# Preparation of the integer FFN weights: cast, high and low split, and wide-weight count redistributed over the engines

A Trainium2 kernel in raw Bass, reviewed for correctness before it was run.

## The reference

~~~python
import numpy as np
import jax
import jax.numpy as jnp
def _softmax(x, axis=-1):
    return jax.nn.softmax(x, axis=axis)
def _gelu(x):
    return jax.nn.gelu(x, approximate=True)
def _silu(x):
    return jax.nn.silu(x)
def _sigmoid(x):
    return jax.nn.sigmoid(x)
def _layernorm(x, axis=-1, eps=1e-05):
    m = jnp.mean(x, axis=axis, keepdims=True)
    v = jnp.var(x, axis=axis, keepdims=True)
    return (x - m) / jnp.sqrt(v + eps)
def _scatter_add(tgt, idx, src, axis=0):
    return tgt.at[idx].add(src)
def _segment_sum(src, seg, n):
    return jax.ops.segment_sum(src, seg, n)
kernel_name = 'mk_seq_postln_d1_jaxref_r4_234f24'
def setup_inputs(seed: int=0):
    np.random.seed(seed)
    _w = jnp.asarray
    def _L0_attn_setup():
        import jax, jax.numpy as jnp
        import numpy as np
        D_MODEL = 256
        NUM_HEADS = 4
        KEY_DIM = 256
        VALUE_DIM = 512
        HEAD_QK = KEY_DIM // NUM_HEADS
        HEAD_V = VALUE_DIM // NUM_HEADS
        EPS = 1e-05
        CHUNK = 64
        ROPE_BASE = 10000.0
        def apply_rotary(q, k):
            n, d = (q.shape[1], q.shape[-1])
            inv_freq = 1.0 / ROPE_BASE ** (jnp.arange(0, d, 2, dtype=jnp.float32) / d)
            t = jnp.arange(n, dtype=jnp.float32)
            freqs = jnp.outer(t, inv_freq)
            cos = jnp.cos(freqs)[None, :, None, :]
            sin = jnp.sin(freqs)[None, :, None, :]
            def rot(x):
                x1, x2 = jnp.split(x, 2, axis=-1)
                return jnp.concatenate([x1 * cos - x2 * sin, x2 * cos + x1 * sin], axis=-1)
            return (rot(q), rot(k))
        def chunk_retention(q, k, v, gamma, chunk=CHUNK):
            B, H, N, dk = q.shape
            dv = v.shape[-1]
            NC = N // chunk
            qc = jnp.moveaxis(q.reshape(B, H, NC, chunk, dk), 2, 0)
            kc = jnp.moveaxis(k.reshape(B, H, NC, chunk, dk), 2, 0)
            vc = jnp.moveaxis(v.reshape(B, H, NC, chunk, dv), 2, 0)
            idx = jnp.arange(chunk)
            rel = idx[:, None] - idx[None, :]
            D = jnp.where(rel >= 0, gamma[:, None, None] ** rel, 0.0)
            cross_q = (gamma[:, None] ** (idx + 1))[None, :, :, None]
            cross_k = (gamma[:, None] ** (chunk - 1 - idx))[None, :, :, None]
            gC = (gamma ** chunk)[None, :, None, None]
            def step(S, qkv):
                qb, kb, vb = qkv
                attn = jnp.einsum('bhid,bhjd->bhij', qb, kb) * D[None]
                o_intra = jnp.einsum('bhij,bhjd->bhid', attn, vb)
                o_inter = jnp.einsum('bhid,bhde->bhie', qb * cross_q, S)
                S_new = gC * S + jnp.einsum('bhjd,bhje->bhde', kb * cross_k, vb)
                return (S_new, o_intra + o_inter)
            S0 = jnp.zeros((B, H, dk, dv), dtype=q.dtype)
            _, o = jax.lax.scan(step, S0, (qc, kc, vc))
            return jnp.moveaxis(o, 0, 2).reshape(B, H, N, dv)
        def rmsnorm(x, w):
            var = jnp.mean(x * x, axis=-1, keepdims=True)
            return x * jax.lax.rsqrt(var + EPS) * w
        key = jax.random.key(seed)
        ks = jax.random.split(key, 7)
        B, N = (2, 1024)
        s = 0.02
        return {'x': jax.random.normal(ks[0], (B, N, D_MODEL), dtype=jnp.float32), 'Wq': jax.random.normal(ks[1], (D_MODEL, D_MODEL), dtype=jnp.float32) * s, 'Wk': jax.random.normal(ks[2], (D_MODEL, D_MODEL), dtype=jnp.float32) * s, 'Wv': jax.random.normal(ks[3], (D_MODEL, VALUE_DIM), dtype=jnp.float32) * s, 'Wg': jax.random.normal(ks[4], (D_MODEL, VALUE_DIM), dtype=jnp.float32) * s, 'Wo': jax.random.normal(ks[5], (VALUE_DIM, D_MODEL), dtype=jnp.float32) * s, 'gn_weight': jnp.ones((HEAD_V,), dtype=jnp.float32)}
    _L0_attn_in = _L0_attn_setup()
    def _L0_ffn_setup():
        import jax, jax.numpy as jnp
        import numpy as np
        DIM = 256
        HIDDEN = 768
        SCALE = 1.0 / 127.0
        def _dequant(w_int, dtype):
            return w_int.astype(dtype) * jnp.asarray(SCALE, dtype)
        key = jax.random.key(seed)
        k_x, k_g, k_u, k_d = jax.random.split(key, 4)
        x = jax.random.normal(k_x, (4, 512, DIM), dtype=jnp.float32)
        w_gate = jax.random.randint(k_g, (HIDDEN, DIM), -127, 128, dtype=jnp.int32)
        w_up = jax.random.randint(k_u, (HIDDEN, DIM), -127, 128, dtype=jnp.int32)
        w_down = jax.random.randint(k_d, (DIM, HIDDEN), -127, 128, dtype=jnp.int32)
        return {'x': x, 'w_gate': w_gate, 'w_up': w_up, 'w_down': w_down}
    _L0_ffn_in = _L0_ffn_setup()
    _d = {'L0_attn_x': _L0_attn_in['x'], 'L0_attn_Wq': _L0_attn_in['Wq'], 'L0_attn_Wk': _L0_attn_in['Wk'], 'L0_attn_Wv': _L0_attn_in['Wv'], 'L0_attn_Wg': _L0_attn_in['Wg'], 'L0_attn_Wo': _L0_attn_in['Wo'], 'L0_attn_gn_weight': _L0_attn_in['gn_weight'], 'L0_ffn_w_gate': _L0_ffn_in['w_gate'], 'L0_ffn_w_up': _L0_ffn_in['w_up'], 'L0_ffn_w_down': _L0_ffn_in['w_down']}
    _x0 = _d['L0_attn_x']
    _d['L0_attn_x'] = jax.random.normal(jax.random.fold_in(jax.random.key(seed), 1), (8, 512, 256), dtype=_x0.dtype)
    del _x0
    return _d
def reference(L0_attn_x, L0_attn_Wq, L0_attn_Wk, L0_attn_Wv, L0_attn_Wg, L0_attn_Wo, L0_attn_gn_weight, L0_ffn_w_gate, L0_ffn_w_up, L0_ffn_w_down):
    def _L0_attn_ref(x, Wq, Wk, Wv, Wg, Wo, gn_weight):
        import jax, jax.numpy as jnp
        import numpy as np
        D_MODEL = 256
        NUM_HEADS = 4
        KEY_DIM = 256
        VALUE_DIM = 512
        HEAD_QK = KEY_DIM // NUM_HEADS
        HEAD_V = VALUE_DIM // NUM_HEADS
        EPS = 1e-05
        CHUNK = 64
        ROPE_BASE = 10000.0
        def apply_rotary(q, k):
            n, d = (q.shape[1], q.shape[-1])
            inv_freq = 1.0 / ROPE_BASE ** (jnp.arange(0, d, 2, dtype=jnp.float32) / d)
            t = jnp.arange(n, dtype=jnp.float32)
            freqs = jnp.outer(t, inv_freq)
            cos = jnp.cos(freqs)[None, :, None, :]
            sin = jnp.sin(freqs)[None, :, None, :]
            def rot(x):
                x1, x2 = jnp.split(x, 2, axis=-1)
                return jnp.concatenate([x1 * cos - x2 * sin, x2 * cos + x1 * sin], axis=-1)
            return (rot(q), rot(k))
        def chunk_retention(q, k, v, gamma, chunk=CHUNK):
            B, H, N, dk = q.shape
            dv = v.shape[-1]
            NC = N // chunk
            qc = jnp.moveaxis(q.reshape(B, H, NC, chunk, dk), 2, 0)
            kc = jnp.moveaxis(k.reshape(B, H, NC, chunk, dk), 2, 0)
            vc = jnp.moveaxis(v.reshape(B, H, NC, chunk, dv), 2, 0)
            idx = jnp.arange(chunk)
            rel = idx[:, None] - idx[None, :]
            D = jnp.where(rel >= 0, gamma[:, None, None] ** rel, 0.0)
            cross_q = (gamma[:, None] ** (idx + 1))[None, :, :, None]
            cross_k = (gamma[:, None] ** (chunk - 1 - idx))[None, :, :, None]
            gC = (gamma ** chunk)[None, :, None, None]
            def step(S, qkv):
                qb, kb, vb = qkv
                attn = jnp.einsum('bhid,bhjd->bhij', qb, kb) * D[None]
                o_intra = jnp.einsum('bhij,bhjd->bhid', attn, vb)
                o_inter = jnp.einsum('bhid,bhde->bhie', qb * cross_q, S)
                S_new = gC * S + jnp.einsum('bhjd,bhje->bhde', kb * cross_k, vb)
                return (S_new, o_intra + o_inter)
            S0 = jnp.zeros((B, H, dk, dv), dtype=q.dtype)
            _, o = jax.lax.scan(step, S0, (qc, kc, vc))
            return jnp.moveaxis(o, 0, 2).reshape(B, H, N, dv)
        def rmsnorm(x, w):
            var = jnp.mean(x * x, axis=-1, keepdims=True)
            return x * jax.lax.rsqrt(var + EPS) * w
        B, N, _ = x.shape
        H = NUM_HEADS
        q1 = (x @ Wq).reshape(B, N, H, HEAD_QK)
        k1 = (x @ Wk).reshape(B, N, H, HEAD_QK)
        q1, k1 = apply_rotary(q1, k1)
        q = jnp.transpose(q1, (0, 2, 1, 3)) * HEAD_QK ** (-0.5)
        k = jnp.transpose(k1, (0, 2, 1, 3))
        v = jnp.transpose((x @ Wv).reshape(B, N, H, HEAD_V), (0, 2, 1, 3))
        gamma = 1.0 - jnp.exp2(-5.0 - jnp.arange(H, dtype=jnp.float32))
        o = chunk_retention(q, k, v, gamma)
        o = jnp.transpose(o, (0, 2, 1, 3))
        o = rmsnorm(o, gn_weight)
        g = jax.nn.silu(x @ Wg)
        o = o.reshape(B, N, VALUE_DIM) * g
        return o @ Wo
    def _L0_ffn_ref(x, w_gate, w_up, w_down):
        import jax, jax.numpy as jnp
        import numpy as np
        DIM = 256
        HIDDEN = 768
        SCALE = 1.0 / 127.0
        def _dequant(w_int, dtype):
            return w_int.astype(dtype) * jnp.asarray(SCALE, dtype)
        wg = _dequant(w_gate, x.dtype)
        wu = _dequant(w_up, x.dtype)
        wd = _dequant(w_down, x.dtype)
        gate = jnp.einsum('bsd,hd->bsh', x, wg)
        up = jnp.einsum('bsd,hd->bsh', x, wu)
        h = jax.nn.silu(gate) * up
        return jnp.einsum('bsh,dh->bsd', h, wd)
    x = L0_attn_x
    x = _layernorm(x + _L0_attn_ref(x, L0_attn_Wq, L0_attn_Wk, L0_attn_Wv, L0_attn_Wg, L0_attn_Wo, L0_attn_gn_weight), axis=-1)
    x = _layernorm(x + _L0_ffn_ref(x, L0_ffn_w_gate, L0_ffn_w_up, L0_ffn_w_down), axis=-1)
    return x
_drawn_inputs = setup_inputs
def setup_inputs(seed=0):
    import zlib
    import numpy as np
    out = dict(_drawn_inputs(seed))
    spreads = {'L0_attn_gn_weight': (1.0, 0.6)}
    factors = {}
    for name, (base, spread) in spreads.items():
        noise = np.random.default_rng([zlib.crc32(name.encode()), seed]).standard_normal(out[name].shape)
        drawn = base * np.exp(spread * noise) if base else spread * noise
        out[name] = jnp.asarray(drawn.astype(out[name].dtype))
    for name, factor in factors.items():
        out[name] = (out[name] * factor).astype(out[name].dtype)
    return out
~~~

## The kernel before

This version passed the check below.

~~~python
from contextlib import ExitStack
import numpy as np
import concourse.bass as bass
from concourse import mybir
F32 = mybir.dt.float32
F32R = mybir.dt.float32r
I32 = mybir.dt.int32
ALU = mybir.AluOpType
ACT = mybir.ActivationFunctionType
P = 128
D = 256
KD = D // P
H = 4
DK = 64
DV = 128
V = H * DV
HID = 768
HB = HID // P
SEQ = 512
TS = SEQ // P
EPS = 1e-5
ROPE_BASE = 10000.0
SCALE = float(np.float32(1.0 / 127.0))
X1T_LAG, DOWN_LAG = 3, 6
FFN_LAG = 4
def rope_tables():
    f32 = np.float32
    inv_freq = (f32(1.0) / np.power(f32(ROPE_BASE), np.arange(0, DK, 2, dtype=f32) / f32(DK))).astype(f32)
    angle = np.outer(np.arange(SEQ, dtype=f32), inv_freq).astype(f32)
    cos, sin = np.cos(angle).astype(np.float64), np.sin(angle).astype(np.float64)
    gamma = 1.0 - np.exp2(-5.0 - np.arange(H))
    steps = np.arange(SEQ) - SEQ // 2
    decay = np.stack([gamma ** steps[:, None] * DK ** -0.5, gamma ** -steps[:, None]], 1)
    wave = np.stack([np.stack([cos, cos], 1), np.stack([-sin, sin], 1)], 1)
    full = decay[:, None, :, :, None, None] * wave[:, :, None, None]
    full = full.reshape(TS, P, 2, 2 * H * DK).transpose(1, 0, 2, 3)
    return np.ascontiguousarray(full.astype(f32))
def build_block(nc, xT, x, w_proj, w_o, gn, w_ffn, w_down, rope, out):
    tokens = x.shape[0]
    NT = tokens // P
    NSEQ = NT // TS
    LAST = NT + DOWN_LAG
    FIRST_LOOP = 2
    with ExitStack() as ctx:
        def sb(name, shape, dt=F32):
            return ctx.enter_context(nc.sbuf_tensor(name, shape, dt))
        def bank(name):
            return ctx.enter_context(nc.psum_tensor(name, [P, 512], F32))
        def sem(name):
            return ctx.enter_context(nc.semaphore(name))
        wp_hi = sb("wp_hi", [P, 3, KD, 512], F32R)
        wp_lo = sb("wp_lo", [P, 3, KD, 512], F32R)
        wo_raw = sb("wo_raw", [P, H, D])
        wo_hi = sb("wo_hi", [P, H, D], F32R)
        wo_lo = sb("wo_lo", [P, H, D], F32R)
        gn_sb = sb("gn_sb", [P, 1])
        NF = KD * 2 * HID + HB * D
        wf_int = sb("wf_int", [P, NF], I32)
        wp_raw = wf_int[:, 0:3 * KD * 512].bitcast(F32).rearrange("p (c k n) -> p c k n", c=3, k=KD)
        wf_hi = sb("wf_hi", [P, NF], F32R)
        wf_lo = sb("wf_lo", [P, NF], F32R)
        rope_sb = sb("rope_sb", [P, TS, 2, 512])
        ident = sb("ident", [P, P])
        causal = sb("causal", [P, H, P])
        ones = sb("ones", [P, P])
        eps = sb("eps", [P, H])
        half_neg = sb("half_neg", [P, H])
        wide_rows = sb("wide_rows", [P, 1])
        wide_flag = sb("wide_flag", [P, 1], I32)
        def gate_up(w, k, kind, hb):
            at = (k * 2 + kind) * HID + hb * P
            return w[:, at:at + P]
        def down_w(w, hb):
            at = KD * 2 * HID + hb * D
            return w[:, at:at + D]
        xT_raw = sb("xT_raw", [P, 2, KD, 2 * P])
        xT_hi = sb("xT_hi", [P, 2, KD, 2 * P], F32R)
        xT_lo = sb("xT_lo", [P, 2, KD, 2 * P], F32R)
        x_sb = sb("x_sb", [P, 4, D])
        rot_c = sb("rot_c", [P, 512])
        rot_s = sb("rot_s", [P, 512])
        qk = sb("qk", [P, 2, 512])
        kT = sb("kT", [P, 2, 2, P])
        qT = sb("qT", [P, 2, 2, 2, P])
        v_sb = sb("v_sb", [P, 2, V])
        g_sb = sb("g_sb", [P, 2, V])
        attn = sb("attn", [P, 2, H, P])
        state = sb("state", [P, 2, DV])
        sq = sb("sq", [P, P])
        ms = sb("ms", [P, 2, H])
        ms_eps = sb("ms_eps", [P, 2, H])
        rms = sb("rms", [P, 2, H])
        y = sb("y", [P, V])
        yT_hi = sb("yT_hi", [P, V], F32R)
        yT_lo = sb("yT_lo", [P, V], F32R)
        z1 = sb("z1", [P, D])
        st1 = sb("st1", [P, 6])
        mv1 = sb("mv1", [P, 2])
        ve1 = sb("ve1", [P, 1])
        rs1 = sb("rs1", [P, 1])
        x1 = sb("x1", [P, 4, D])
        x1_late = sb("x1_late", [P, 4, D])
        x1T_hi = sb("x1T_hi", [P, 2, KD, 2 * P], F32R)
        x1T_lo = sb("x1T_lo", [P, 2, KD, 2 * P], F32R)
        act_g = sb("act_g", [P, 2, 2 * P])
        h_full = sb("h_full", [P, 2, 2 * P])
        h_hi = sb("h_hi", [P, 2, HB, 2 * P], F32R)
        h_lo = sb("h_lo", [P, 2, HB, 2 * P], F32R)
        z2 = sb("z2", [P, D])
        st2 = sb("st2", [P, 6])
        mv2 = sb("mv2", [P, 2])
        ve2 = sb("ve2", [P, 1])
        rs2 = sb("rs2", [P, 1])
        x2 = sb("x2", [P, 2, D])
        b_rows = [bank("b_rows0"), bank("b_rows1")]
        b_turn = bank("b_turn")
        b_score = bank("b_score")
        b_o = bank("b_o")
        b_state = bank("b_state")
        b_ffn = [bank("b_ffn0"), bank("b_ffn1")]
        wp_in = [sem(f"wp_in{c}") for c in range(3)]
        wo_in, wf_in, gn_in = sem("wo_in"), sem("wf_in"), sem("gn_in")
        rope_in = [sem(f"rope_in{t}") for t in range(TS)]
        xT_in = [sem(f"xT_in{r}") for r in range(2)]
        x_in = [sem(f"x_in{r}") for r in range(2)]
        consts = sem("consts")
        wp_high, wp_split = sem("wp_high"), sem("wp_split")
        wo_scaled, wo_high, wo_split = sem("wo_scaled"), sem("wo_high"), sem("wo_split")
        wf_cast, wf_high, wf_split = sem("wf_cast"), sem("wf_high"), sem("wf_split")
        wide_counted, wide_summed, wide_known = sem("wide_counted"), sem("wide_summed"), sem("wide_known")
        xT_high, xT_split = sem("xT_high"), sem("xT_split")
        qk_done, v_done, g_done = sem("qk_done"), sem("v_done"), sem("g_done")
        rot_parts, rotated = sem("rot_parts"), sem("rotated")
        qkT_done, qkT_copied = sem("qkT_done"), sem("qkT_copied")
        v_copied, g_gated = sem("v_copied"), sem("g_gated")
        scores_done, masked = sem("scores_done"), sem("masked")
        o_done, state_done, state_copied = sem("o_done"), sem("state_done"), sem("state_copied")
        squared, ms_ready, rms_ready, y_ready = sem("squared"), sem("ms_ready"), sem("rms_ready"), sem("y_ready")
        yT_done, yT_high, yT_split = sem("yT_done"), sem("yT_high"), sem("yT_split")
        wo_done, z1_ready, z1_stats, z1_moments = sem("wo_done"), sem("z1_ready"), sem("z1_stats"), sem("z1_moments")
        z1_var, z1_rstd, x1_ready = sem("z1_var"), sem("z1_rstd"), sem("x1_ready")
        x1T_done, x1T_high, x1T_split = sem("x1T_done"), sem("x1T_high"), sem("x1T_split")
        x1_kept = sem("x1_kept")
        ffn_done = [sem(f"ffn_done{j}") for j in range(3)]
        silu_done = [sem(f"silu_done{j}") for j in range(3)]
        h_ready = [sem(f"h_ready{j}") for j in range(3)]
        h_high = [sem(f"h_high{j}") for j in range(3)]
        h_split = [sem(f"h_split{j}") for j in range(3)]
        down_done, z2_ready, z2_stats, z2_moments = sem("down_done"), sem("z2_ready"), sem("z2_stats"), sem("z2_moments")
        z2_var, z2_rstd, x2_ready = sem("z2_var"), sem("z2_rstd"), sem("x2_ready")
        stored = [sem(f"stored{r}") for r in range(2)]
        def exists(n, lo=0):
            return not isinstance(n, int) or lo <= n < NT
        def is_slot(s, n):
            return isinstance(s, int) and s == n
        def ffn_slot(s):
            return not isinstance(s, int) or FFN_LAG <= s < NT + FFN_LAG
        def states_to(q, t):
            return 3 * q + min(t + 1, TS - 1)
        def row_bank(t, k):
            return b_rows[(5 * t + k) % 2]
        def walk(eng, slot, first=0, loop=True):
            for s in range(first, FIRST_LOOP * TS):
                slot(s, s // TS, s % TS)
            with eng.Fori(FIRST_LOOP, NSEQ) as q:
                for t in range(TS):
                    slot(TS * q + t, q, t)
            for s in range(NT, LAST):
                slot(s, s // TS, s % TS)
        def walk_to_last(eng, slot):
            for s in range(FIRST_LOOP * TS):
                slot(s, s // TS, s % TS, s + 2 < NT)
            with eng.Fori(FIRST_LOOP, NSEQ - 1) as q:
                for t in range(TS):
                    slot(TS * q + t, q, t, True)
            for s in range(TS * (NSEQ - 1), LAST):
                slot(s, s // TS, s % TS, s + 2 < NT)
        def back(q, t, lag):
            d = t - lag
            return q + d // TS, d % TS
        block = ctx.enter_context(nc.Block())
        @block.sync
        def _(sp):
            def load_xT(pair, ring):
                sp.dma_start(xT_raw[:, ring], xT[:, :, bass.ds(pair * 2 * P, 2 * P)]).then_inc(xT_in[ring], 16)
            def load_x(pair, ring):
                rows = x[bass.ds(pair * 2 * P, 2 * P), :].rearrange("(a p) d -> p a d", p=P)
                sp.dma_start(x_sb[:, 2 * ring:2 * ring + 2, :], rows).then_inc(x_in[ring], 16)
            load_xT(0, 0)
            sp.dma_start(wp_raw[:, 0], w_proj[:, 0]).then_inc(wp_in[0], 16)
            sp.dma_start(rope_sb[:, 0], rope[:, 0]).then_inc(rope_in[0], 16)
            sp.dma_start(wp_raw[:, 1], w_proj[:, 1]).then_inc(wp_in[1], 16)
            sp.dma_start(wp_raw[:, 2], w_proj[:, 2]).then_inc(wp_in[2], 16)
            sp.dma_start(rope_sb[:, 1], rope[:, 1]).then_inc(rope_in[1], 16)
            load_xT(1, 1)
            sp.dma_start(wo_raw[:], w_o).then_inc(wo_in, 16)
            sp.dma_start(gn_sb[:], gn).then_inc(gn_in, 16)
            load_x(0, 0)
            for t in range(2, TS):
                sp.dma_start(rope_sb[:, t], rope[:, t]).then_inc(rope_in[t], 16)
            load_x(1, 1)
            sp.wait_ge(wp_split, 3)
            sp.dma_start(wf_int[:, 0:KD * 2 * HID], w_ffn).then_inc(wf_in, 16)
            sp.dma_start(wf_int[:, KD * 2 * HID:NF], w_down).then_inc(wf_in, 16)
            def slot(s, q, t):
                if t % 2 == 1:
                    ring = t // 2
                    pair = 2 * q + t // 2 + 2
                    if not isinstance(s, int) or 2 * pair < NT:
                        sp.wait_ge(xT_split, s + 1)
                        load_xT(pair, ring)
                m = s - 3
                if t % 2 == 0 and exists(m) and (not isinstance(s, int) or m + 4 < NT):
                    qm, tm = back(q, t, 3)
                    sp.wait_ge(z1_ready, m + 1)
                    load_x(2 * qm + tm // 2 + 2, tm // 2)
                n = s - DOWN_LAG
                if exists(n):
                    qn, tn = back(q, t, DOWN_LAG)
                    sp.wait_ge(x2_ready, n + 1)
                    sp.dma_start(out[bass.ds(n * P, P), :], x2[:, tn % 2, :]).then_inc(stored[tn % 2], 16)
            for s in range(0, FIRST_LOOP * TS):
                slot(s, s // TS, s % TS)
            with sp.Fori(FIRST_LOOP, NSEQ - 1) as q:
                for t in range(TS):
                    slot(TS * q + t, q, t)
            for s in range(TS * (NSEQ - 1), LAST):
                slot(s, s // TS, s % TS)
            for r in range(2):
                sp.wait_ge(stored[r], 16 * (NT // 2))
        @block.tensor
        def _(pe):
            def wait_bank(s, k, stages):
                n, banks = len(stages), 2 if len(stages) == len(row_stages) else 1
                for d in range(banks, 6 * n, banks):
                    back_slots, stage = divmod(k - d, n)
                    lag, read = stages[stage]
                    m = s + back_slots - lag
                    if exists(m):
                        pe.wait_ge(read, m + 1)
                        return
            row_stages = [(0, rot_parts), (0, v_copied), (0, g_gated), (2, z1_ready), (DOWN_LAG, z2_ready)]
            turn_stages = [(1, qkT_copied), (X1T_LAG, x1T_split), (2, yT_split)]
            def split_product(dst, stat, mov):
                n = len(stat)
                for i in range(n):
                    (sh, sl), (mh, ml) = stat[i], mov[i]
                    passes = [(sh, mh), (sh, ml), (sl, mh)]
                    passes = [p for p in passes if p[0] is not None and p[1] is not None]
                    for j, (a, b) in enumerate(passes):
                        mm = pe.matmul(dst, a, b, start=(i == 0 and j == 0),
                                       stop=(i == n - 1 and j == len(passes) - 1))
                return mm
            def slot(s, q, t, wide):
                now = exists(s)
                n1 = s - 1
                q1, t1 = back(q, t, 1)
                if exists(n1):
                    pe.wait_ge(rotated, n1 + 1)
                    wait_bank(s, 0, turn_stages)
                    for b in range(4):
                        mm = pe.transpose(b_turn[:, b * P:(b + 1) * P], qk[:, t1 % 2, b * P:(b + 1) * P], ident[:])
                    mm.then_inc(qkT_done, 1)
                def project(c, done):
                    ring, at = (t // 2) % 2, (t % 2) * P
                    stat = [(xT_hi[:, ring, k, at:at + P], xT_lo[:, ring, k, at:at + P]) for k in range(KD)]
                    mov = [(wp_hi[:, c, k, :], wp_lo[:, c, k, :]) for k in range(KD)]
                    split_product(row_bank(t, c)[:], stat, mov).then_inc(done, 1)
                if now:
                    pe.wait_ge(xT_split, s + 1)
                    if is_slot(s, 0):
                        pe.wait_ge(wp_split, 1)
                    wait_bank(s, 0, row_stages)
                    project(0, qk_done)
                if exists(n1):
                    pe.wait_ge(qkT_copied, n1 + 1)
                    if exists(n1 - 1):
                        pe.wait_ge(masked, n1)
                    for pr in range(2):
                        mm = pe.matmul(b_score[:, pr * 2 * P:(pr + 1) * 2 * P], kT[:, t1 % 2, pr, :],
                                       qT[:, t1 % 2, pr].rearrange("p a b -> p (a b)"), start=True, stop=True)
                    mm.then_inc(scores_done, 1)
                n3 = s - X1T_LAG
                if exists(n3):
                    q3, t3 = back(q, t, 3)
                    pe.wait_ge(x1_ready, n3 + 1)
                    wait_bank(s, 1, turn_stages)
                    for k in range(KD):
                        mm = pe.transpose(b_turn[:, k * P:(k + 1) * P], x1[:, (t - 3) % 4, k * P:(k + 1) * P], ident[:])
                    mm.then_inc(x1T_done, 1)
                if now:
                    if is_slot(s, 0):
                        pe.wait_ge(wp_split, 2)
                    wait_bank(s, 1, row_stages)
                    project(1, v_done)
                if exists(n1):
                    pe.wait_ge(masked, n1 + 1)
                    pe.wait_ge(v_copied, n1 + 1)
                    if exists(n1 - 1):
                        pe.wait_ge(y_ready, n1)
                    if t1 > 0:
                        pe.wait_ge(state_copied, states_to(q1, t1 - 1))
                    for h in range(H):
                        dst = b_o[:, h * DV:(h + 1) * DV]
                        if t1 > 0:
                            pe.matmul(dst, qT[:, t1 % 2, h // 2, h % 2, :], state[:, h // 2, :], start=True, stop=False)
                        mm = pe.matmul(dst, attn[:, t1 % 2, h, :], v_sb[:, t1 % 2, h * DV:(h + 1) * DV],
                                       start=(t1 == 0), stop=True)
                    mm.then_inc(o_done, 1)
                    if t1 < TS - 1:
                        if t1 == 0 and exists(n1 - 2):
                            pe.wait_ge(state_copied, states_to(q1, t1) - 1)
                        for pr in range(2):
                            mm = pe.matmul(b_state[:, pr * 256:(pr + 1) * 256],
                                           qk[:, t1 % 2, 256 + pr * P:256 + (pr + 1) * P],
                                           v_sb[:, t1 % 2, pr * 256:(pr + 1) * 256],
                                           start=(t1 == 0 and pr == 0), stop=(t1 == TS - 2),
                                           skip_group_check=True)
                        mm.then_inc(state_done, 1)
                n2 = s - 2
                q2, t2 = back(q, t, 2)
                if exists(n2):
                    pe.wait_ge(y_ready, n2 + 1)
                    wait_bank(s, 2, turn_stages)
                    for h in range(H):
                        mm = pe.transpose(b_turn[:, h * P:(h + 1) * P], y[:, h * P:(h + 1) * P], ident[:])
                    mm.then_inc(yT_done, 1)
                if now:
                    if is_slot(s, 0):
                        pe.wait_ge(wp_split, 3)
                    wait_bank(s, 2, row_stages)
                    project(2, g_done)
                def gate_up_block(j):
                    hb = 3 * (t % 2) + j
                    ring = ((t - FFN_LAG) // 2) % 2
                    dst = b_ffn[(3 * t + j) % 2]
                    f = s - FFN_LAG
                    if j == 2:
                        pe.wait_ge(h_ready[0], f + 1)
                    elif exists(f - 1):
                        pe.wait_ge(h_ready[j + 1], f)
                    mov = [(x1T_hi[:, ring, k, :], x1T_lo[:, ring, k, :]) for k in range(KD)]
                    for kind in range(2):
                        stat = [(gate_up(wf_hi, k, kind, hb), gate_up(wf_lo, k, kind, hb) if wide else None)
                                for k in range(KD)]
                        mm = split_product(dst[:, kind * 256:(kind + 1) * 256], stat, mov)
                    mm.then_inc(ffn_done[j], 1)
                if ffn_slot(s):
                    pe.wait_ge(x1T_split, s - 2 if t % 2 == 0 else s - 3)
                    gate_up_block(0)
                if exists(n2):
                    pe.wait_ge(yT_split, n2 + 1)
                    if is_slot(s, 2):
                        pe.wait_ge(wo_split, 1)
                    wait_bank(s, 3, row_stages)
                    stat = [(yT_hi[:, h * P:(h + 1) * P], yT_lo[:, h * P:(h + 1) * P]) for h in range(H)]
                    mov = [(wo_hi[:, h, :], wo_lo[:, h, :]) for h in range(H)]
                    split_product(row_bank(t, 3)[:, 0:D], stat, mov).then_inc(wo_done, 1)
                if ffn_slot(s):
                    gate_up_block(1)
                n6 = s - DOWN_LAG
                if exists(n6):
                    ring, at = ((t - DOWN_LAG) // 2) % 2, (t % 2) * P
                    for j in range(3):
                        pe.wait_ge(h_split[j], s - FFN_LAG if t % 2 == 0 else s - FFN_LAG - 1)
                    wait_bank(s, 4, row_stages)
                    stat = [(h_hi[:, ring, hb, at:at + P], h_lo[:, ring, hb, at:at + P]) for hb in range(HB)]
                    mov = [(down_w(wf_hi, hb), down_w(wf_lo, hb) if wide else None) for hb in range(HB)]
                    split_product(row_bank(t, 4)[:, 0:D], stat, mov).then_inc(down_done, 1)
                if ffn_slot(s):
                    gate_up_block(2)
            pe.wait_ge(consts, 1)
            for s in range(FFN_LAG):
                slot(s, s // TS, s % TS, False)
            pe.wait_ge(wide_counted, 1)
            pe.wait_ge(wf_split, 1)
            pe.matmul(b_ffn[0][:, 0:1], ones[:], wide_rows[:], start=True, stop=True).then_inc(wide_summed, 1)
            pe.wait_ge(wide_known, 1)
            wide = pe.value_load(wide_flag[0:1, 0:1])
            with pe.If(wide != 0):
                walk(pe, lambda s, q, t: slot(s, q, t, True), FFN_LAG)
            with pe.Else():
                walk(pe, lambda s, q, t: slot(s, q, t, False), FFN_LAG)
        @block.scalar
        def _(act):
            def xT_high_part(s, q, t):
                ring, at = t // 2, (t % 2) * P
                act.wait_ge(xT_in[ring], 16 * (q + 1))
                if exists(s - 4):
                    act.wait_ge(g_done, s - 3)
                act.copy(xT_hi[:, ring, :, at:at + P], xT_raw[:, ring, :, at:at + P]).then_inc(xT_high, 1)
            xT_high_part(0, 0, 0)
            xT_high_part(1, 0, 1)
            for c in range(3):
                act.wait_ge(wp_in[c], 16)
                act.copy(wp_hi[:, c], wp_raw[:, c]).then_inc(wp_high, 1)
            def slot(s, q, t, ahead):
                n1, n2, n3 = s - 1, s - 2, s - 3
                q1, t1 = back(q, t, 1)
                if exists(n1):
                    act.wait_ge(qkT_done, n1 + 1)
                    if is_slot(s, 1):
                        act.wait_ge(consts, 1)
                    if exists(n1 - 2):
                        act.wait_ge(o_done, n1 - 1)
                    half = DK
                    src = b_turn[:].rearrange("p (b n) -> p b n", b=4)
                    act.copy(kT[:, t1 % 2], src[:, 2:4, :])
                    for a in range(2):
                        rows = slice(a * half, (a + 1) * half)
                        last = act.copy(qT[rows, t1 % 2, :, a, :], src[rows, 0:2, :])
                    last.then_inc(qkT_copied, 1)
                if exists(n3):
                    ring, at = ((t - 3) // 2) % 2, ((t - 3) % 2) * P
                    act.wait_ge(x1T_done, n3 + 1)
                    if exists(n3 - 4):
                        act.wait_ge(ffn_done[2], n3 - 2 if (t - 3) % 2 == 0 else n3 - 3)
                    act.copy(x1T_hi[:, ring, :, at:at + P],
                             b_turn[:, 0:KD * P].rearrange("p (k n) -> p k n", k=KD)).then_inc(x1T_high, 1)
                if ahead:
                    xT_high_part(s + 2, *back(q, t, -2))
                n4 = s - 4
                if exists(n4):
                    t4 = back(q, t, 4)[1]
                    act.wait_ge(x1_ready, n4 + 1)
                    if exists(n4 - 4):
                        act.wait_ge(z2_ready, n4 - 3)
                    act.copy(x1_late[:, t4, :], x1[:, t4, :]).then_inc(x1_kept, 1)
                if exists(s):
                    act.wait_ge(v_done, s + 1)
                    if exists(n2):
                        act.wait_ge(o_done, n2 + 1)
                        q2, t2 = back(q, t, 2)
                        act.wait_ge(state_done, states_to(q2, t2))
                    act.copy(v_sb[:, t % 2], row_bank(t, 1)[:]).then_inc(v_copied, 1)
                if exists(n1):
                    act.wait_ge(o_done, n1 + 1)
                    if exists(n1 - 2):
                        act.wait_ge(ms_ready, n1 - 1)
                    for h in range(H):
                        if h > 0 or exists(n1 - 1):
                            act.wait_ge(squared, 4 * n1 + h)
                        act.activation(sq[:], b_o[:, h * DV:(h + 1) * DV], ACT.Square, scale=float(DV) ** -0.5,
                                       accum_out=ms[:, t1 % 2, h:h + 1]).then_inc(squared, 1)
                if exists(n1) and t1 < TS - 1:
                    act.wait_ge(state_done, states_to(q1, t1))
                    for a in range(2):
                        rows = slice(a * DK, (a + 1) * DK)
                        last = act.copy(state[rows], b_state[rows].rearrange("p (c n) -> p c n", c=2)[
                            :, :, a * DV:(a + 1) * DV])
                    last.then_inc(state_copied, 1)
                if exists(n2):
                    act.wait_ge(yT_done, n2 + 1)
                    if exists(n3):
                        act.wait_ge(wo_done, n3 + 1)
                    act.copy(yT_hi[:], b_turn[:]).then_inc(yT_high, 1)
                if exists(s):
                    act.wait_ge(g_done, s + 1)
                    if exists(n2):
                        act.wait_ge(y_ready, n2 + 1)
                    act.activation(g_sb[:, t % 2], row_bank(t, 2)[:], ACT.Silu).then_inc(g_gated, 1)
                if ffn_slot(s):
                    f = s - FFN_LAG
                    ring = ((t - FFN_LAG) // 2) % 2
                    for j in range(3):
                        hb, u = 3 * (t % 2) + j, (3 * t + j) % 2
                        act.wait_ge(ffn_done[j], f + 1)
                        if j == 2:
                            act.wait_ge(h_ready[0], f + 1)
                        elif exists(f - 1):
                            act.wait_ge(h_ready[j + 1], f)
                        act.activation(act_g[:, u], b_ffn[u][:, 0:256], ACT.Silu, scale=SCALE).then_inc(silu_done[j], 1)
                        act.wait_ge(h_ready[j], f + 1)
                        if exists(f - 4):
                            act.wait_ge(down_done, f - 2 if t % 2 == 0 else f - 3)
                        act.copy(h_hi[:, ring, hb], h_full[:, u]).then_inc(h_high[j], 1)
            walk_to_last(act, slot)
        @block.vector
        def _(dve):
            for c in range(3):
                dve.wait_ge(wp_high, c + 1)
                dve.tensor_tensor(wp_lo[:, c], wp_raw[:, c], wp_hi[:, c].bitcast(F32), ALU.subtract).then_inc(wp_split, 1)
            def prepare_wo():
                dve.wait_ge(wo_in, 16)
                dve.wait_ge(gn_in, 16)
                dve.tensor_scalar(wo_raw[:], wo_raw[:], gn_sb[:, 0:1], None, ALU.mult).then_inc(wo_scaled, 1)
                dve.wait_ge(wo_scaled, 1)
                dve.tensor_copy(wo_hi[:], wo_raw[:]).then_inc(wo_high, 1)
                dve.wait_ge(wo_high, 1)
                dve.tensor_tensor(wo_lo[:], wo_raw[:], wo_hi[:].bitcast(F32), ALU.subtract).then_inc(wo_split, 1)
            def count_wide():
                dve.wait_ge(wf_split, 1)
                dve.tensor_scalar(wf_int[:].bitcast(F32), wf_lo[:].bitcast(F32), 0.0, None, ALU.not_equal, ALU.add,
                                  accum_out=wide_rows[:]).then_inc(wide_counted, 1)
                dve.wait_ge(wide_summed, 1)
                dve.tensor_copy(wide_flag[:], b_ffn[0][:, 0:1]).then_inc(wide_known, 1)
            def slot(s, q, t):
                n1, n2, n3, n6 = s - 1, s - 2, s - 3, s - DOWN_LAG
                q1, t1 = back(q, t, 1)
                if is_slot(s, 1):
                    prepare_wo()
                if is_slot(s, 4):
                    count_wide()
                if exists(s):
                    dve.wait_ge(qk_done, s + 1)
                    if isinstance(s, int) and s < TS:
                        dve.wait_ge(rope_in[s], 16)
                    if exists(n1):
                        dve.wait_ge(rotated, n1 + 1)
                    src = row_bank(t, 0)[:]
                    halves = lambda ap: ap.rearrange("p (c e f) -> p c e f", e=2, f=DK // 2)
                    dve.tensor_tensor(rot_c[:], src, rope_sb[:, t, 0, :], ALU.mult)
                    for e in range(2):
                        last = dve.tensor_tensor(halves(rot_s[:])[:, :, e], halves(src)[:, :, 1 - e],
                                                 halves(rope_sb[:, t, 1, :])[:, :, e], ALU.mult)
                    last.then_inc(rot_parts, 1)
                if exists(n1):
                    dve.wait_ge(scores_done, n1 + 1)
                    if is_slot(s, 1):
                        dve.wait_ge(consts, 1)
                    if exists(n1 - 2):
                        dve.wait_ge(o_done, n1 - 1)
                    dve.tensor_tensor(attn[:, t1 % 2].rearrange("p a b -> p (a b)"), b_score[:],
                                      causal[:].rearrange("p a b -> p (a b)"), ALU.mult).then_inc(masked, 1)
                if exists(s):
                    dve.wait_ge(rot_parts, s + 1)
                    if exists(n2):
                        q2, t2 = back(q, t, 2)
                        dve.wait_ge(qkT_done, n2 + 1)
                        dve.wait_ge(state_done, states_to(q2, t2))
                    dve.tensor_tensor(qk[:, t % 2], rot_c[:], rot_s[:], ALU.add).then_inc(rotated, 1)
                if exists(n3):
                    ring, at = ((t - 3) // 2) % 2, ((t - 3) % 2) * P
                    dve.wait_ge(x1T_high, n3 + 1)
                    dve.tensor_tensor(x1T_lo[:, ring, :, at:at + P],
                                      b_turn[:, 0:KD * P].rearrange("p (k n) -> p k n", k=KD),
                                      x1T_hi[:, ring, :, at:at + P].bitcast(F32), ALU.subtract).then_inc(x1T_split, 1)
                if exists(n2):
                    dve.wait_ge(yT_high, n2 + 1)
                    dve.tensor_tensor(yT_lo[:], b_turn[:], yT_hi[:].bitcast(F32), ALU.subtract).then_inc(yT_split, 1)
                if exists(n1):
                    dve.wait_ge(rms_ready, n1 + 1)
                    dve.wait_ge(g_gated, n1 + 1)
                    if exists(n1 - 1):
                        dve.wait_ge(yT_done, n1)
                    for h in range(H):
                        cols = slice(h * DV, (h + 1) * DV)
                        last = dve.scalar_tensor_tensor(y[:, cols], b_o[:, cols], rms[:, t1 % 2, h:h + 1],
                                                        g_sb[:, t1 % 2, cols], ALU.mult, ALU.mult)
                    last.then_inc(y_ready, 1)
                def hidden(j, stats=None, n=None):
                    if stats is not None and exists(n):
                        dve.wait_ge(stats, n + 1)
                    if not ffn_slot(s):
                        return
                    u = (3 * t + j) % 2
                    f = s - FFN_LAG
                    dve.wait_ge(silu_done[j], f + 1)
                    if j == 2:
                        dve.wait_ge(h_split[0], f + 1)
                    elif exists(f - 1):
                        dve.wait_ge(h_split[j + 1], f)
                    dve.tensor_tensor(h_full[:, u], b_ffn[u][:, 256:512], act_g[:, u], ALU.mult).then_inc(h_ready[j], 1)
                hidden(0)
                if exists(n2):
                    q2, t2 = back(q, t, 2)
                    dve.wait_ge(wo_done, n2 + 1)
                    dve.wait_ge(x_in[t2 // 2], 16 * (q2 + 1))
                    if exists(n3):
                        dve.wait_ge(x1_ready, n3 + 1)
                    dve.tensor_tensor(z1[:], row_bank(t, 3)[:, 0:D], x_sb[:, t2, :], ALU.add).then_inc(z1_ready, 1)
                    dve.wait_ge(z1_ready, n2 + 1)
                    dve.bn_stats(st1[:], z1[:]).then_inc(z1_stats, 1)
                hidden(1, z1_stats, n2)
                if exists(n2):
                    dve.bn_aggr(mv1[:], st1[:]).then_inc(z1_moments, 1)
                    dve.wait_ge(z1_rstd, n2 + 1)
                    if exists(n2 - 4):
                        dve.wait_ge(x1_kept, n2 - 3)
                        dve.wait_ge(x1T_done, n2 - 3)
                    dve.tensor_scalar(x1[:, t2, :], z1[:], mv1[:, 0:1], rs1[:, 0:1], ALU.subtract,
                                      ALU.mult).then_inc(x1_ready, 1)
                if exists(n6):
                    q6, t6 = back(q, t, DOWN_LAG)
                    dve.wait_ge(down_done, n6 + 1)
                    dve.wait_ge(x1_kept, n6 + 1)
                    if exists(n6 - 1):
                        dve.wait_ge(x2_ready, n6)
                    dve.scalar_tensor_tensor(z2[:], row_bank(t, 4)[:, 0:D], SCALE * SCALE, x1_late[:, t6, :],
                                             ALU.mult, ALU.add).then_inc(z2_ready, 1)
                    dve.wait_ge(z2_ready, n6 + 1)
                    dve.bn_stats(st2[:], z2[:]).then_inc(z2_stats, 1)
                hidden(2, z2_stats, n6)
                if exists(n6):
                    dve.bn_aggr(mv2[:], st2[:]).then_inc(z2_moments, 1)
                    dve.wait_ge(z2_rstd, n6 + 1)
                    if exists(n6 - 2):
                        dve.wait_ge(stored[t6 % 2], 16 * (2 * q6 + t6 // 2))
                    dve.tensor_scalar(x2[:, t6 % 2, :], z2[:], mv2[:, 0:1], rs2[:, 0:1], ALU.subtract,
                                      ALU.mult).then_inc(x2_ready, 1)
            walk(dve, slot)
        @block.gpsimd
        def _(pool):
            pool.memset(ident[:], 0.0)
            pool.memset(ones[:], 1.0)
            pool.memset(causal[:], 1.0)
            pool.memset(qT[:], 0.0)
            pool.memset(eps[:], EPS)
            pool.memset(half_neg[:], -0.5).then_inc(wf_cast, 1)
            pool.wait_ge(wf_cast, 1)
            pool.affine_select(out=ident[:], in_=ident[:], compare_op=ALU.not_equal, fill=1.0, base=0,
                               pattern=[[-1, P]], channel_multiplier=1)
            pool.affine_select(out=causal[:], in_=causal[:], compare_op=ALU.is_ge, fill=0.0, base=0,
                               pattern=[[0, H], [1, P]], channel_multiplier=-1).then_inc(consts, 1)
            def split_xT(s, q, t):
                ring, at = t // 2, (t % 2) * P
                pool.wait_ge(xT_high, s + 1)
                pool.tensor_tensor(xT_lo[:, ring, :, at:at + P], xT_raw[:, ring, :, at:at + P],
                                   xT_hi[:, ring, :, at:at + P].bitcast(F32), ALU.subtract).then_inc(xT_split, 1)
            split_xT(0, 0, 0)
            split_xT(1, 0, 1)
            def prepare_ffn():
                pool.wait_ge(wf_in, 32)
                for i, n in enumerate(range(0, NF, 512)):
                    pool.tensor_copy(wf_int[:, n:n + 512].bitcast(F32), wf_int[:, n:n + 512]).then_inc(wf_cast, 1)
                pool.wait_ge(wf_cast, 1 + NF // 512)
                pool.tensor_scalar(wf_hi[:], wf_int[:].bitcast(F32), 1.0, None, ALU.mult).then_inc(wf_high, 1)
                pool.wait_ge(wf_high, 1)
                pool.tensor_tensor(wf_lo[:], wf_int[:].bitcast(F32), wf_hi[:].bitcast(F32),
                                   ALU.subtract).then_inc(wf_split, 1)
            def slot(s, q, t, ahead):
                n1, n2, n6 = s - 1, s - 2, s - DOWN_LAG
                q1, t1 = back(q, t, 1)
                if ahead:
                    split_xT(s + 2, *back(q, t, -2))
                if exists(n1):
                    pool.wait_ge(squared, 4 * n1 + 4)
                    if exists(n1 - 2):
                        pool.wait_ge(y_ready, n1 - 1)
                    pool.tensor_tensor(ms_eps[:, t1 % 2], ms[:, t1 % 2], eps[:], ALU.add).then_inc(ms_ready, 1)
                    pool.wait_ge(ms_ready, n1 + 1)
                    pool.tensor_tensor(rms[:, t1 % 2], ms_eps[:, t1 % 2], half_neg[:], ALU.pow).then_inc(rms_ready, 1)
                def low(j):
                    u, hb = (3 * t + j) % 2, 3 * (t % 2) + j
                    ring = ((t - FFN_LAG) // 2) % 2
                    pool.wait_ge(h_high[j], s - FFN_LAG + 1)
                    pool.tensor_tensor(h_lo[:, ring, hb], h_full[:, u], h_hi[:, ring, hb].bitcast(F32),
                                       ALU.subtract).then_inc(h_split[j], 1)
                def inv_std(n, moments, var, rstd, mv, ve, rs):
                    pool.wait_ge(moments, n + 1)
                    pool.tensor_tensor(ve[:], mv[:, 1:2], eps[:, 0:1], ALU.add).then_inc(var, 1)
                    pool.wait_ge(var, n + 1)
                    pool.tensor_tensor(rs[:], ve[:], half_neg[:, 0:1], ALU.pow).then_inc(rstd, 1)
                if ffn_slot(s):
                    low(0)
                if ffn_slot(s):
                    low(1)
                if exists(n2):
                    inv_std(n2, z1_moments, z1_var, z1_rstd, mv1, ve1, rs1)
                if ffn_slot(s):
                    low(2)
                if exists(n6):
                    inv_std(n6, z2_moments, z2_var, z2_rstd, mv2, ve2, rs2)
                if is_slot(s, 1):
                    prepare_ffn()
            walk_to_last(pool, slot)
def kernel(L0_attn_x, L0_attn_Wq, L0_attn_Wk, L0_attn_Wv, L0_attn_Wg, L0_attn_Wo, L0_attn_gn_weight,
           L0_ffn_w_gate, L0_ffn_w_up, L0_ffn_w_down):
    import concourse.bacc as bacc
    from concourse.bass_utils import run_bass_kernel_spmd
    def laid(a):
        return np.ascontiguousarray(np.asarray(a))
    x = laid(L0_attn_x).reshape(-1, D)
    rows = lambda w: w.reshape(-1, P, w.shape[1]).transpose(1, 0, 2)
    proj = np.concatenate([np.asarray(w) for w in (L0_attn_Wq, L0_attn_Wk, L0_attn_Wv, L0_attn_Wg)], 1)
    gate_up = np.concatenate([np.asarray(L0_ffn_w_gate).T, np.asarray(L0_ffn_w_up).T], 1)
    arrays = {
        "in_xT": laid(rows(x.T)),
        "in_x": x,
        "in_w_proj": laid(rows(proj).reshape(P, KD, 3, 512).transpose(0, 2, 1, 3)),
        "in_w_o": laid(rows(np.asarray(L0_attn_Wo))),
        "in_gn": laid(L0_attn_gn_weight).reshape(P, 1),
        "in_w_ffn": laid(rows(gate_up).reshape(P, KD * 2 * HID)),
        "in_w_down": laid(rows(np.asarray(L0_ffn_w_down).T).reshape(P, HB * D)),
        "in_rope": rope_tables(),
    }
    nc = bacc.Bacc("TRN2", target_bir_lowering=False, num_devices=1)
    args = [nc.dram_tensor(n, a.shape, mybir.dt.from_np(a.dtype), kind="ExternalInput").ap()
            for n, a in arrays.items()]
    out = nc.dram_tensor("out_0", x.shape, F32, kind="ExternalOutput").ap()
    build_block(nc, *args, out)
    result = run_bass_kernel_spmd(nc, [arrays], core_ids=[0])
    return result.results[0]["out_0"].reshape(np.asarray(L0_attn_x).shape)
~~~

## The change

The FFN weights arrive as int32 and must become a float32r high part, a low part and a flag saying whether any low part is nonzero. The change takes this work off GpSimd, where it was a chunked in-place cast followed by two further passes. ScalarE now casts the integers straight to `wf_hi` in slot 2. VectorE subtracts and counts in slot 3, and the flag readback stays in slot 4, so GpSimd is free for its per-token work during start-up.

~~~diff
--- before.py
+++ after.py
@@ -125,9 +125,9 @@
         x_in = [sem(f"x_in{r}") for r in range(2)]
         consts = sem("consts")
         wp_high, wp_split = sem("wp_high"), sem("wp_split")
         wo_scaled, wo_high, wo_split = sem("wo_scaled"), sem("wo_high"), sem("wo_split")
-        wf_cast, wf_high, wf_split = sem("wf_cast"), sem("wf_high"), sem("wf_split")
+        filled, wf_high, wf_split = sem("filled"), sem("wf_high"), sem("wf_split")
         wide_counted, wide_summed, wide_known = sem("wide_counted"), sem("wide_summed"), sem("wide_known")
         xT_high, xT_split = sem("xT_high"), sem("xT_split")
         qk_done, v_done, g_done = sem("qk_done"), sem("v_done"), sem("g_done")
         rot_parts, rotated = sem("rot_parts"), sem("rotated")
@@ -396,8 +396,11 @@
                 act.copy(wp_hi[:, c], wp_raw[:, c]).then_inc(wp_high, 1)
             def slot(s, q, t, ahead):
                 n1, n2, n3 = s - 1, s - 2, s - 3
                 q1, t1 = back(q, t, 1)
+                if is_slot(s, 2):
+                    act.wait_ge(wf_in, 32)
+                    act.copy(wf_hi[:], wf_int[:]).then_inc(wf_high, 1)
                 if exists(n1):
                     act.wait_ge(qkT_done, n1 + 1)
                     if is_slot(s, 1):
                         act.wait_ge(consts, 1)
@@ -488,20 +491,23 @@
                 dve.tensor_copy(wo_hi[:], wo_raw[:]).then_inc(wo_high, 1)
                 dve.wait_ge(wo_high, 1)
                 dve.tensor_tensor(wo_lo[:], wo_raw[:], wo_hi[:].bitcast(F32), ALU.subtract).then_inc(wo_split, 1)
             def count_wide():
+                dve.wait_ge(wf_high, 1)
+                dve.tensor_tensor(wf_lo[:], wf_int[:], wf_hi[:].bitcast(F32), ALU.subtract).then_inc(wf_split, 1)
                 dve.wait_ge(wf_split, 1)
                 dve.tensor_scalar(wf_int[:].bitcast(F32), wf_lo[:].bitcast(F32), 0.0, None, ALU.not_equal, ALU.add,
                                   accum_out=wide_rows[:]).then_inc(wide_counted, 1)
-                dve.wait_ge(wide_summed, 1)
-                dve.tensor_copy(wide_flag[:], b_ffn[0][:, 0:1]).then_inc(wide_known, 1)
             def slot(s, q, t):
                 n1, n2, n3, n6 = s - 1, s - 2, s - 3, s - DOWN_LAG
                 q1, t1 = back(q, t, 1)
                 if is_slot(s, 1):
                     prepare_wo()
+                if is_slot(s, 3):
+                    count_wide()
                 if is_slot(s, 4):
-                    count_wide()
+                    dve.wait_ge(wide_summed, 1)
+                    dve.tensor_copy(wide_flag[:], b_ffn[0][:, 0:1]).then_inc(wide_known, 1)
                 if exists(s):
                     dve.wait_ge(qk_done, s + 1)
                     if isinstance(s, int) and s < TS:
                         dve.wait_ge(rope_in[s], 16)
@@ -605,10 +611,10 @@
             pool.memset(ones[:], 1.0)
             pool.memset(causal[:], 1.0)
             pool.memset(qT[:], 0.0)
             pool.memset(eps[:], EPS)
-            pool.memset(half_neg[:], -0.5).then_inc(wf_cast, 1)
-            pool.wait_ge(wf_cast, 1)
+            pool.memset(half_neg[:], -0.5).then_inc(filled, 1)
+            pool.wait_ge(filled, 1)
             pool.affine_select(out=ident[:], in_=ident[:], compare_op=ALU.not_equal, fill=1.0, base=0,
                                pattern=[[-1, P]], channel_multiplier=1)
             pool.affine_select(out=causal[:], in_=causal[:], compare_op=ALU.is_ge, fill=0.0, base=0,
                                pattern=[[0, H], [1, P]], channel_multiplier=-1).then_inc(consts, 1)
@@ -618,17 +624,8 @@
                 pool.tensor_tensor(xT_lo[:, ring, :, at:at + P], xT_raw[:, ring, :, at:at + P],
                                    xT_hi[:, ring, :, at:at + P].bitcast(F32), ALU.subtract).then_inc(xT_split, 1)
             split_xT(0, 0, 0)
             split_xT(1, 0, 1)
-            def prepare_ffn():
-                pool.wait_ge(wf_in, 32)
-                for i, n in enumerate(range(0, NF, 512)):
-                    pool.tensor_copy(wf_int[:, n:n + 512].bitcast(F32), wf_int[:, n:n + 512]).then_inc(wf_cast, 1)
-                pool.wait_ge(wf_cast, 1 + NF // 512)
-                pool.tensor_scalar(wf_hi[:], wf_int[:].bitcast(F32), 1.0, None, ALU.mult).then_inc(wf_high, 1)
-                pool.wait_ge(wf_high, 1)
-                pool.tensor_tensor(wf_lo[:], wf_int[:].bitcast(F32), wf_hi[:].bitcast(F32),
-                                   ALU.subtract).then_inc(wf_split, 1)
             def slot(s, q, t, ahead):
                 n1, n2, n6 = s - 1, s - 2, s - DOWN_LAG
                 q1, t1 = back(q, t, 1)
                 if ahead:
@@ -660,10 +657,8 @@
                 if ffn_slot(s):
                     low(2)
                 if exists(n6):
                     inv_std(n6, z2_moments, z2_var, z2_rstd, mv2, ve2, rs2)
-                if is_slot(s, 1):
-                    prepare_ffn()
             walk_to_last(pool, slot)
 def kernel(L0_attn_x, L0_attn_Wq, L0_attn_Wk, L0_attn_Wv, L0_attn_Wg, L0_attn_Wo, L0_attn_gn_weight,
            L0_ffn_w_gate, L0_ffn_w_up, L0_ffn_w_down):
     import concourse.bacc as bacc
~~~

## The check

The check is the build for the chip, then a run in the instruction-level simulator with its race detector on. The run must end, and the outputs must be finite and agree with the reference within bounds. The ways it can end:

A. it passes
B. a data race: two accesses to the same memory (SBUF, PSUM or DRAM) that nothing orders, a PSUM bank conflict among them
C. a semaphore race: a wait that different increments can meet, or an increment or clear that is not ordered with a wait and can change what the wait sees
D. deadlock or hang: instructions wait on each other for ever, whether the build finds the cycle, the simulator stops, or the run times out
E. NaN or inf turns up in an output or on the way
F. wrong values: finite, but they differ from the reference by more than the check allows
G. a read of memory that was never written or still holds another tile's data, or an access out of bounds
H. the build refuses the kernel: no space, an operand or instruction that the hardware rules do not allow, or a check of the builder such as low-precision accumulation
I. the chip stops the program with an error

## The review, before the run

**`wf_int`, the riskiest buffer.** It aliases `wp_raw`, so three parties touch it.
- SP refills it only after `sp.wait_ge(wp_split, 3)`. Each `wp_split` increment follows VectorE's wait on `wp_high`, so both readers of `wp_raw` are finished.
- ScalarE reads it after `act.wait_ge(wf_in, 32)`. Two DMAs add 16 each, so 32 is the full total and no partial count can satisfy the wait.
- VectorE reads it after `dve.wait_ge(wf_high, 1)`. That orders it behind the ScalarE copy and, through that copy, behind the DMAs. `xT_raw` already reaches GpSimd through the same kind of transitive edge.
- The count overwrites it with its elementwise output. ScalarE's read is covered by `wf_high`. VectorE's own read is covered by `dve.wait_ge(wf_split, 1)`, which also covers the read of `wf_lo`.

**`wf_hi` and `wf_lo`.** Each has one writer. PE waits on `wide_counted` and `wf_split` before the walk that uses them. `wf_split` follows `wf_high`, so the ScalarE write is ordered before PE's reads. PE slots 0 to 3 never touch these tensors, because `ffn_slot` needs `s >= 4` and the down product's `exists(n6)` needs `s >= 6`.

**Semaphore counts.** `wf_high` gets one increment (ScalarE), `wf_split` one (VectorE) and `wide_counted` one. `wide_summed` and `wide_known` also get one each. `filled` gets one from the last memset and is waited at 1, as `wf_cast` was. No reference to `wf_cast` remains. `is_slot` fires only for Python integers, and slots 2, 3 and 4 lie inside the eight unrolled slots, so each block is emitted once.

**Deadlock.** ScalarE blocks at the head of slot 2 on the DMA. That DMA depends on `wp_split`, which is finished before VectorE enters slot 0. Reaching ScalarE slot 2 needs PE and VectorE only through slot 1.

VectorE blocks at the head of slot 3 on `wf_high`, issued at the head of ScalarE slot 2. Nothing in ScalarE slot 2 waits for VectorE slot 3.

PE finishes slot 3 using VectorE work up to slot 3, then waits for `wide_counted`, which is issued early in that slot. VectorE waits for `wide_summed` only in slot 4, and PE issues that matmul before its own slot 4. The chain is acyclic. Leaving the `wide_summed` wait in slot 4 matters, because PE's sum comes after all of its slot 3.

**PSUM.** The sum goes to column 0 of `b_ffn[0]`, which has no earlier writer. VectorE reads it after `wide_summed`. The first gate block in slot 4 uses `b_ffn[0]` again, but PE has passed `wide_known` by then.

**GpSimd running earlier.** Removing `prepare_ffn` removes a delay, so its other writes need real edges. `xT_lo` reuse follows `xT_high`, itself behind `g_done`. `ms_eps` and `rms` reuse waits for `y_ready`. `ve1` and `rs1` follow the moments semaphore, which VectorE raises after consuming the previous value. The same waits already carry the steady loop, where the preparation never ran.

**Types and numerics.** This deserves the least trust. `act.copy(wf_hi[:], wf_int[:])` reads int32 and writes float32r. The new `tensor_tensor` takes int32 beside fp32. The Trainium skill's VectorE page says integer operands are converted to fp32 internally, exactly below 2^24, and its ScalarE page gives fp32 compute. Weights lie in -127 to 127, so the high part is exact, `wf_lo` is zero and the flag is 0. The float32r operands are still written as F32R by their producing instructions. A builder rule against mixed input types is the one route that the code itself does not close.

**Space and shapes.** `NF` is 3072 + 1536 = 4608 on every operand. All operands start at partition 0. No tensor or semaphore is added in total.

Chances: A 89%, B 2%, C 1%, D 2%, E 0.5%, F 1.5%, G 0.5%, H 3%, I 0.5%.

Forecast: A

## The result

The version passed the check.

## An earlier try

An earlier version of this change deadlocked:

~~~text
DeadlockException: Deadlock detected!
simulate(): machine quiescent with 6 timeline(s) still parked — deadlock:
  core 0 I-3106: parked on SemWait { wait: SyncWait { sync_type: semaphore, id: 139, ant_name: Some("o_done"), wait_mode: sem_ge_imm, wait_value: Some(3), wait_reg: None }, receive_overhead_ns: 4 }
  core 0 I-377: parked on SemWait { wait: SyncWait { sync_type: semaphore, id: 138, ant_name: Some("masked"), wait_mode: sem_ge_imm, wait_value: Some(3), wait_reg: None }, receive_overhead_ns: 12 }
  core 0 I-4020: parked on SemWait { wait: SyncWait { sync_type: semaphore, id: 124, ant_name: Some("wide_summed"), wait_mode: sem_ge_imm, wait_value: Some(1), wait_reg: None }, receive_overhead_ns: 7 }
  core 0 I-4023: parked on DeviceAcquire { device: Engine { engine: DVE, component: WAIT_STAGE }, role: OTHER, parts: DeviceParts { mask: 65535, mode: 0 } }
  core 0 I-4707: parked on SemWait { wait: SyncWait { sync_type: semaphore, id: 142, ant_name: Some("squared"), wait_mode: sem_ge_imm, wait_value: Some(12), wait_reg: None }, receive_overhead_ns: 8 }
[cut]
~~~

From that version to this one:

~~~diff
--- before.py
+++ after.py
@@ -497,8 +497,6 @@
                 dve.wait_ge(wf_split, 1)
                 dve.tensor_scalar(wf_int[:].bitcast(F32), wf_lo[:].bitcast(F32), 0.0, None, ALU.not_equal, ALU.add,
                                   accum_out=wide_rows[:]).then_inc(wide_counted, 1)
-                dve.wait_ge(wide_summed, 1)
-                dve.tensor_copy(wide_flag[:], b_ffn[0][:, 0:1]).then_inc(wide_known, 1)
             def slot(s, q, t):
                 n1, n2, n3, n6 = s - 1, s - 2, s - 3, s - DOWN_LAG
                 q1, t1 = back(q, t, 1)
@@ -506,6 +504,9 @@
                     prepare_wo()
                 if is_slot(s, 3):
                     count_wide()
+                if is_slot(s, 4):
+                    dve.wait_ge(wide_summed, 1)
+                    dve.tensor_copy(wide_flag[:], b_ffn[0][:, 0:1]).then_inc(wide_known, 1)
                 if exists(s):
                     dve.wait_ge(qk_done, s + 1)
                     if isinstance(s, int) and s < TS:
~~~

## Why

**The wait for the sum decides the case.** The earlier try differs from this version only in where VectorE waits for `wide_summed` and copies the flag. There the two lines closed `count_wide()`, which runs at the head of VectorE's slot 3. Here they stand at the head of slot 4.

Consider the earlier try in code order. VectorE raises `masked` once per slot from slot 1, so the count is 2 when it enters slot 3. The third increment stands after `count_wide()`. VectorE therefore waits for `wide_summed` while still owing `masked` its third increment.

On PE, slot 3 has `n1 = 2`, so `pe.wait_ge(masked, n1 + 1)` asks for 3. The sum matmul comes only after `for s in range(FFN_LAG)` has finished slots 0 to 3. PE therefore stood before the matmul that VectorE needed, and VectorE before the mask that PE needed.

The tool text agrees: one wait on `masked` for 3 and one on `wide_summed` for 1. The other two semaphore waits follow. ScalarE in slot 3 waits for `o_done` at 3, and GpSimd waits for `squared` at 4*2 + 4 = 12.

In the version that passed, VectorE completes slot 3 before it waits. PE then gets `masked`, `x1T_split`, `rot_parts` and `yT_split` from that slot, finishes its own slot 3 and issues the sum. PE's next wait is `wide_known`, which VectorE raises at the head of slot 4 before needing any slot 4 work from PE.

**The cast is early enough.** `dve.wait_ge(wf_high, 1)` also stands at the head of VectorE's slot 3. ScalarE raises `wf_high` at the head of its slot 2, and nothing before that point needs VectorE's slot 3. Had the copy stood after ScalarE's slot 3 wait `act.wait_ge(o_done, n1 + 1)`, the same kind of cycle would have closed through `masked` (not run).

**`wf_int` is safe over its three lives.** SP refills the memory behind `wp_raw` only after `sp.wait_ge(wp_split, 3)`. ScalarE waits for `wf_in` at 32, the total of two DMAs. The count writes its elementwise result over `wf_int`. ScalarE's read is closed by `wf_high`, and VectorE's own read by `dve.wait_ge(wf_split, 1)`. That last wait also orders the read of `wf_lo`. The Trainium skill's VectorE page says the drain does not make a same-engine read after write safe, so the wait is not decoration. A version without it was not run.

**The bank of the sum.** The matmul writes column 0 of `b_ffn[0]`, and the first gate block in slot 4 uses that bank too. `pe.wait_ge(wide_known, 1)` puts VectorE's read between the two.

**Numbers.** The weights lie within -127 to 127. Whatever float32r kept in `wf_hi`, `wf_lo` is computed from those stored bits. A nonzero remainder would set the flag and select the three-pass branch.

**What is not settled.** The pass does not show which branch PE took or how much time the move saved. The tool text is cut, so the sixth parked timeline is unseen. No run isolates the direct int32 read on ScalarE or VectorE. The pass shows only that the build and the simulator accept both.

## On a chip

The Trainium skill's VectorE page says integer operands are converted to fp32 and are exact below 2^24, which covers these weights on VectorE. For the ScalarE copy from int32 to float32r, nothing shown is a chip measurement, so its result there and the time gained stay open.

## The review in hindsight

The forecast was right. The step that decided it was "Leaving the `wide_summed` wait in slot 4 matters, because PE's sum comes after all of its slot 3." The earlier try, with that wait in slot 3, deadlocked.

One step was thinner than it should have been. "PE finishes slot 3 using VectorE work up to slot 3" names no semaphore. Counting `pe.wait_ge(masked, n1 + 1)` at slot 3 gives 3, against two increments before VectorE's slot 3. That would have shown the cycle avoided here in two lines.

The largest share of doubt after a pass went to the build refusing mixed int32 and fp32 inputs. The build accepted them. The place that had already failed in an earlier try was the slot of the readback; the review gave deadlock as a whole 2%.

## What to carry to other kernels

When a preparation step moves to an earlier slot of an engine that also serves the steady pipeline, separate what it produces from what it waits for. For each wait, list what this engine still owes after it, and check that the producer can reach its increment without any of it. Here the count could move to slot 3, but the wait for the sum could not stand at the head of that slot, because the producer first needed increments that VectorE raises later in it.
